# A change to a kernel

A Trainium2 kernel in raw Bass. Each change is traced through the code before it is run; then its result is given, and at the end why.

## The inputs

The reference program's inputs, by name, type and shape:

~~~text
L0_attn_X: float32 [2, 1024, 128]
L0_attn_Wq: float32 [8, 8]
L0_attn_Wk: float32 [8, 8]
L0_attn_Wv: float32 [8, 8]
L0_attn_Wo: float32 [128, 128]
L0_attn_bo: float32 [128]
L0_ffn_w_gate: float32 [128, 8]
L0_ffn_b_gate: float32 [8]
L0_ffn_W1: float32 [8, 128, 512]
L0_ffn_b1: float32 [8, 512]
L0_ffn_W2: float32 [8, 512, 128]
L0_ffn_b2: float32 [8, 128]
L1_attn_W_attn: float32 [128, 384]
L1_attn_b_attn: float32 [384]
L1_attn_W_proj: float32 [128, 128]
L1_attn_b_proj: float32 [128]
L1_attn_bias_table: float32 [32, 16]
L1_ffn_W_gate: float32 [128, 8]
L1_ffn_b_gate: float32 [8]
L1_ffn_W1: float32 [8, 128, 128]
L1_ffn_b1: float32 [8, 128]
L1_ffn_W2: float32 [8, 128, 128]
L1_ffn_b2: float32 [8, 128]
L2_attn_Wq: float32 [128, 128]
L2_attn_bq: float32 [128]
L2_attn_Wk: float32 [128, 128]
L2_attn_bk: float32 [128]
L2_attn_Wv: float32 [128, 128]
L2_attn_bv: float32 [128]
L2_attn_Wo: float32 [128, 128]
L2_attn_bo: float32 [128]
L2_ffn_w_gate: float32 [352, 128]
L2_ffn_w_up: float32 [352, 128]
L2_ffn_w_down: float32 [128, 352]
L3_attn_ln_w: float32 [128]
L3_attn_ln_b: float32 [128]
L3_attn_Wh: float32 [128, 512]
L3_attn_bh: float32 [512]
L3_attn_Wqk: float32 [128, 128]
L3_attn_bqk: float32 [128]
L3_attn_qk_w: float32 [4, 128]
L3_attn_qk_b: float32 [4, 128]
L3_attn_rel_table: float32 [32]
L3_attn_Wout: float32 [256, 128]
L3_attn_bout: float32 [128]
L3_ffn_attn_mask: bool [512, 512]
L3_ffn_Wg: float32 [128, 16]
L3_ffn_Wq: float32 [16, 128, 64]
L3_ffn_bq: float32 [16, 64]
L3_ffn_Wkv: float32 [16, 128, 128]
L3_ffn_bkv: float32 [16, 128]
L3_ffn_Wo: float32 [16, 64, 128]
L3_ffn_bo: float32 [128]
L3_ffn_ln_g: float32 [128]
L3_ffn_ln_b: float32 [128]
~~~

## The kernel

This version passes the check below. Parts that the changes do not touch are left out, as marked.

~~~python
from contextlib import ExitStack
import numpy as np
import concourse.bass as bass
from concourse import mybir
F32 = mybir.dt.float32
BF16 = mybir.dt.bfloat16
I32 = mybir.dt.int32
ALU = mybir.AluOpType
ACT = mybir.ActivationFunctionType
AX = mybir.AxisListType
P = 128
BATCH = 2
SEQ = 1024
TOK = BATCH * SEQ
NT = TOK // P
BT = SEQ // P
HEADS = 16
HD = P // HEADS
PARTS = 3
PAIRS = ((0, 0), (0, 1), (1, 0), (1, 1), (0, 2), (2, 0))
NP_ = len(PAIRS)
ROWS = HD * NP_
SROWS = ROWS + 2
VW = 32
QUAD = 4
NQUAD = BATCH * HEADS // QUAD
LN_EPS = 1e-5
NEG = -1e30
BUCKETS = 32
NEAR = 2 * P
EXPERTS = 8
class Order:
    def __init__(self, nc, ctx, eng, name):
        self.eng, self.sem, self.n, self.base = eng, nc.alloc_semaphore(name), 0, None
    def done(self, ins):
        self.n += 1
        ins.then_inc(self.sem, 1)
    def settle(self):
        if self.base is None:
            self.eng.wait_ge(self.sem, self.n)
        else:
            self.eng.wait_ge(self.sem, self.base + self.n)
    def step(self, ins):
        self.done(ins)
        self.settle()
    def enter(self, index, per_turn):
        self.start, self.turn, self.base = self.n, per_turn, index * per_turn
    def leave(self, turns):
        assert self.n - self.start == self.turn, (self.n - self.start, self.turn)
        self.n, self.base = self.start + self.turn * turns, None
def rows_bcast(ap, parts):
    return ap.rearrange("(a n) -> a n", a=1).to_broadcast([parts, ap.shape[0]])
def column(ap):
    return ap.rearrange("(n a) -> n a", a=1)
def norm_phase(nc, S, name):
    with nc.cleanup_on_exit(), ExitStack() as ctx:
        sb = lambda n, s, d=F32: ctx.enter_context(nc.sbuf_tensor(f"{name}_{n}", s, d))
        sem = lambda n: nc.alloc_semaphore(f"{name}_{n}")
# ... lines 59 to 63 left out
        tp = ctx.enter_context(nc.psum_tensor(f"{name}_tp", [P, 4, 4, P], F32))
# ... lines 65 to 83 left out
        def _(act):
            act.wait_ge(var_ready, 1)
            nc.scalar.activation(std[:], mv[:, :, 1], ACT.Sqrt, bias=eps[:]).then_inc(std_ready, 1)
            for g in range(NT // 4):
                act.wait_ge(turned, g + 1)
                nc.scalar.copy(S.xnT[:, g * 512:(g + 1) * 512],
                               tp[:, g].rearrange("p a b -> p (a b)")).then_inc(copied, 1)
            act.wait_ge(copied, NT // 4)
        @block.tensor
        def _(pe):
            for g in range(NT // 4):
                pe.wait_ge(xn_ready, 4 * g + 4)
                for t in range(4 * g, 4 * g + 4):
                    last = nc.tensor.transpose(tp[:, g, t % 4, :], S.xn[:, t, :], S.ident[:])
                last.then_inc(turned, 1)
def split_phase(nc, S, name, layer):
    with nc.cleanup_on_exit(), ExitStack() as ctx:
        sb = lambda n, s, d=F32: ctx.enter_context(nc.sbuf_tensor(f"{name}_{n}", s, d))
        sem = lambda n: nc.alloc_semaphore(f"{name}_{n}")
# ... lines 103 to 106 left out
        ps = ctx.enter_context(nc.psum_tensor(f"{name}_ps", [P, 2, 2, 512], F32))
        pv = ctx.enter_context(nc.psum_tensor(f"{name}_pv", [P, 2, 512], F32))
# ... lines 109 to 169 left out
        def _(pool):
            nc.gpsimd.memset(S.vo[:, 1:, :], 0.0).then_inc(v_filled, 1)
            pool.wait_ge(v_filled, 1)
            nc.gpsimd.memset(v[:, :, :, :, HD:HD + 1], 1.0).then_inc(v_filled, 1)
        @block.sync
        def _(sp):
            for i, (b, side) in enumerate(jobs):
                sp.wait_ge(split, i + 1)
                for n, pair in enumerate(PAIRS):
                    sp.dma_start(S.stack[b, :, n, side, :], parts[:, i % 2, pair[side], :]
                                 ).then_inc(stored[i % 2], 16)
            for s in range(2):
                sp.wait_ge(stored[s], 16 * NP_ * (len(jobs) // 2))
def attention_phase(nc, S, name, causal, loads=(), weights=None):
    units = [(pr, qt, jj) for pr in range(2) for qt in range(BT) for jj in range(2)]
    uses = units[:2] + ["late"] + units[2:18] + ["turn"] + units[18:]
    USES = len(uses)
    LATE, TURN = uses.index("late"), uses.index("turn")
    LEAD = 8
    PAIR_END = [uses.index((pr, BT - 1, 1)) + 1 for pr in range(2)]
# ... lines 190 to 194 left out
    G = len(groups)
    STEPS = QUAD * G
    NE = 3
    A_DMA, B_DMA = (96, 144) if causal else (64, 80)
    assert USES % 2 == 0 and G % 2 == 0 and sum(share) == USES
    with nc.cleanup_on_exit(), ExitStack() as ctx:
        sb = lambda n, s, d=F32: ctx.enter_context(nc.sbuf_tensor(f"{name}_{n}", s, d))
        sem = lambda n: nc.alloc_semaphore(f"{name}_{n}")
# ... lines 203 to 213 left out
        mbank = ctx.enter_context(nc.psum_tensor(f"{name}_mbank", [P, 2, SEQ], F32))
        ebank = ctx.enter_context(nc.psum_tensor(f"{name}_ebank", [P, NE, 512], F32))
        acc = ctx.enter_context(nc.psum_tensor(f"{name}_acc", [P, 512], F32))
# ... lines 217 to 226 left out
        def _(sp):
            def load_a(q, pr):
                for jj in range(2):
                    for s, dst in enumerate((S.a_still[64 * jj:64 * jj + ROWS, pr, jj, :],
                                             S.a_moving[64 * jj:64 * jj + ROWS, pr, :])):
                        sp.dma_start(dst, a_src[pr, jj, s][bass.ds(q, 1)].rearrange("o r t -> (o r) t")
                                     ).then_inc(a_loaded[pr], 16)
                    if causal:
                        sp.dma_start(bias_a[:, 2 * pr + jj, :], S.hankel(q * QUAD + (2 * pr + jj), 0)
                                     ).then_inc(a_loaded[pr], 16)
            def load_b(q, buf):
                for jj in range(2):
                    for s, dst in enumerate((S.b_moving[64 * jj:64 * jj + ROWS, buf],
                                             S.b_still[64 * jj:64 * jj + ROWS, buf, :, jj, :])):
                        sp.dma_start(dst, b_src[jj, s][bass.ds(q, 1)].rearrange("o r pr t -> (o r) pr t")
                                     ).then_inc(b_loaded[buf], 16)
                sp.dma_start(slot_v[:, buf].rearrange("p j t c -> p (j t c)"),
                             S.vo[:, bass.ds(q + 1, 1), :].rearrange("p o c -> p (o c)")).then_inc(b_loaded[buf], 16)
                if causal:
                    for j in range(QUAD):
                        sp.dma_start(bias_b[:, buf, j], S.hankel(q * QUAD + j, None)).then_inc(b_loaded[buf], 16)
            def load_rows(pr, buf):
                for jj in range(2):
                    for i in range(2):
                        row = 64 * jj + ROWS + i
                        sp.dma_start(S.b_moving[row:row + 1, buf, pr, :],
                                     mparts[jj * BT:(jj + 1) * BT, pr, i, :]).then_inc(rows_loaded[pr], 16)
            def quad(q, buf, first=False, reuse=True, more=True):
                if not first:
                    sp.wait_ge(m_empty, q * USES + (LATE + 3))
                    load_rows(1, 1 - buf)
# ... lines 258 to 269 left out
            load_a(0, 1)
            quad(0, 0, first=True, reuse=False)
            quad(1, 1, reuse=False)
            with sp.Fori(1, NQUAD // 2 - 1) as i:
                quad(i * 2, 0)
                quad(i * 2 + 1, 1)
            quad(NQUAD - 2, 0)
            quad(NQUAD - 1, 1, more=False)
            sp.wait_ge(m_empty, NQUAD * USES + 3)
            load_rows(1, (NQUAD - 1) % 2)
        @block.gpsimd
        def _(pool):
            for dst, src in loads:
                pool.dma_start(dst, src).then_inc(late_loaded, 16)
            if loads:
                pool.wait_ge(late_loaded, 16 * len(loads))
        @block.tensor
        def _(pe):
            def transpose_maxima(index, bank, pr):
                pe.wait_ge(m_empty, index)
                nc.tensor.transpose(mbank[0:2 * BT, bank, 0:P], negmax[:, pr, :], S.ident[:]).then_inc(m_full, 1)
            def a_use(q, use):
                bank = use % 2
# ... lines 293 to 300 left out
                for h in range(2):
                    lo, hi = 512 * h, min(512 * (h + 1), width)
                    if lo >= hi:
                        continue
                    near = [kt for kt in (qt - 1, qt) if causal and 4 * h <= kt < 4 * h + 4]
                    last = nc.tensor.matmul(mbank[:, bank, lo:hi], S.a_still[:, pr, jj, qt * P:(qt + 1) * P],
                                            S.a_moving[:, pr, lo:hi], start=True, stop=not near)
                    for kt in near:
                        last = nc.tensor.matmul(mbank[:, bank, kt * P:(kt + 1) * P],
                                                bias_a[:, 2 * pr + jj, (qt - kt) * P:(qt - kt + 1) * P],
                                                S.anti[:], start=False, stop=kt == near[-1])
                last.then_inc(m_full, 1)
            def scores(q, g, j, buf):
# ... lines 314 to 319 left out
                step = q * STEPS + s
                pe.wait_ge(p_full, step + (NE if s == 0 and (STEPS - 1) % NE == 0 else 1))
                lo = lows[g]
                near = [qt for qt in (kt, kt + 1) if causal and 4 * h <= qt < 4 * h + 4]
                last = nc.tensor.matmul(ebank[:, s % NE, lo:512], S.b_still[:, buf, pr, jj, kt * P:(kt + 1) * P],
                                        S.b_moving[:, buf, pr, 512 * h + lo:512 * (h + 1)],
                                        start=True, stop=not near)
                if near:
                    a, b = (near[0] - kt) * P, (near[-1] + 1 - kt) * P
                    at = near[0] * P - 512 * h
                    for part in range(PARTS):
                        last = nc.tensor.matmul(ebank[:, s % NE, at:at + b - a], S.anti[:],
                                                bias_b[:, buf, j, part, a:b], start=False, stop=part == PARTS - 1)
                last.then_inc(e_full, 1)
            def values(q, g, buf):
                h, kt = groups[g]
                if kt == 0:
                    pe.wait_ge(acc_empty, q * 2 + (h + 1))
                pe.wait_ge(p_full, q * STEPS + (g * QUAD + QUAD + NE))
                lo = lows[g]
                for j in range(QUAD):
                    last = nc.tensor.matmul(acc[32 * j:32 * (j + 1), lo:512], slot_v[:, buf, j, kt, :],
                                            probs[:, g % 2, j, lo:512], start=kt == 0,
                                            stop=g + 1 == G or groups[g + 1][0] != h)
                last.then_inc(p_empty, 1)
            def turn(q, buf, half, ahead, after):
                pe.wait_ge(b_loaded[buf], half * B_DMA + B_DMA)
                use = LEAD
                for g in range(G):
# ... lines 349 to 351 left out
                    def some(i):
                        for n in todo[cut[i]:cut[i + 1]]:
                            if n < USES and ahead:
                                a_use(q + 1, n)
                            elif n >= USES and after:
                                a_use(q + 2, n - USES)
                    scores(q, g, 0, buf)
# ... lines 359 to 366 left out
                values(q, G - 1, buf)
            pe.sem_inc(p_empty, 2)
            pe.wait_ge(zeroed, 1)
            for use in range(USES):
                a_use(0, use)
            for use in range(LEAD):
                a_use(1, use)
            with pe.Fori(0, NQUAD // 2 - 1) as i:
                turn(i * 2, 0, i, True, True)
                turn(i * 2 + 1, 1, i, True, True)
            turn(NQUAD - 2, 0, NQUAD // 2 - 1, True, False)
            transpose_maxima(NQUAD * USES + 2, 0, 1)
            turn(NQUAD - 1, 1, NQUAD // 2 - 1, False, False)
        @block.scalar
        def _(act):
            act.sem_inc(p_full, NE)
            act.sem_inc(acc_empty, 1)
            def copy_out(u, h):
                end = max(g for g in range(G) if groups[g][0] == h)
                act.wait_ge(p_empty, u * G + (end + 3))
                nc.scalar.copy(S.vo[:, bass.ds(u, 1), 512 * h:512 * (h + 1)].rearrange("p o q -> p (o q)"),
                               acc[:]).then_inc(acc_empty, 1)
            with act.Fori(0, NQUAD) as u:
                for g, (h, kt) in enumerate(groups):
                    act.wait_ge(p_empty, u * G + (g + 1))
                    for j in range(QUAD):
                        s = g * QUAD + j
                        act.wait_ge(e_full, u * STEPS + (s + 1))
                        if h == 1 and kt == 0 and j == 3:
                            copy_out(u, 0)
                        nc.scalar.activation(probs[:, g % 2, j, lows[g]:512], ebank[:, s % NE, lows[g]:512],
# ... lines 398 to 400 left out
        def _(dve):
            dve.sem_inc(m_empty, 2)
            nc.vector.memset(negmax[:], 0.0).then_inc(zeroed, 1)
            dve.wait_ge(zeroed, 1)
            def split(index, number, loads, bank, pr):
                dve.wait_ge(m_full, index)
                if loads is not None:
                    dve.wait_ge(rows_loaded[pr], loads)
                src = mbank[0:2 * BT, bank, 0:P]
                nc.vector.tensor_copy(mparts[:, pr, 0, :], src).then_inc(part_ready, 1)
                dve.wait_ge(part_ready, number)
                nc.vector.tensor_tensor(mparts[:, pr, 1, :], src, mparts[:, pr, 0, :],
                                        ALU.subtract).then_inc(m_empty, 1)
            def quad(q, loaded, earlier):
                for use, what in enumerate(uses):
# ... lines 416 to 420 left out
                    else:
# ... lines 422 to 424 left out
                        nc.vector.tensor_reduce(negmax[:, pr, at:at + 1],
                                                mbank[:, use % 2, 0:(qt + 1) * P if causal else SEQ],
                                                AX.X, ALU.max, negate=True).then_inc(m_empty, 1)
            quad(0, False, False)
            quad(1, True, False)
            with dve.Fori(2, NQUAD) as u:
                quad(u, True, True)
            split(NQUAD * USES + 1, NQUAD * 2 + 1, NQUAD * 64 - 64, 0, 1)
# ... lines 433 to 437 left out
def project_phase(nc, S, name, w, bias, linear=None):
    BQ = HEADS // QUAD
    with nc.cleanup_on_exit(), ExitStack() as ctx:
        sb = lambda n, s, d=F32: ctx.enter_context(nc.sbuf_tensor(f"{name}_{n}", s, d))
        sem = lambda n: nc.alloc_semaphore(f"{name}_{n}")
# ... lines 443 to 447 left out
        op = ctx.enter_context(nc.psum_tensor(f"{name}_op", [P, 2, 512], F32))
        tp = ctx.enter_context(nc.psum_tensor(f"{name}_tp", [P, 2, 512], F32))
        pr = ctx.enter_context(nc.psum_tensor(f"{name}_pr", [P, 2, 512], F32))
# ... lines 451 to 455 left out
        def _(pe):
            for i in range(NT + 2):
                if i < NT:
# ... lines 459 to 463 left out
                    for q in range(0 if linear else BQ):
                        last = nc.tensor.transpose(
                            op[:, i % 2, q * P:(q + 1) * P],
                            S.vo[:, i // BT * BQ + q, i % BT * P:(i % BT + 1) * P], S.ident[:])
                    last.then_inc(o_turned, 1)
                t = i - 1
                if 0 <= t < NT:
                    pe.wait_ge(y_ready, t + 1)
                    if t >= 2:
                        pe.wait_ge(copied, t - 1)
                    nc.tensor.transpose(tp[:, t % 2, 0:P], y[:, t % 2, :], S.ident[:]).then_inc(y_turned, 1)
                t = i - 2
                if t >= 0:
# ... lines 477 to 511 left out
        def _(act):
            for t in range(NT):
                act.wait_ge(y_turned, t + 1)
                if t >= 2:
                    act.wait_ge(product, t - 1)
                nc.scalar.copy(yT[:, t % 2, :], tp[:, t % 2, 0:P]).then_inc(copied, 1)
            act.wait_ge(copied, NT)
def moe_phase(nc, S, name, top, w_gate, gate_bias, w1, b1, w2, b2):
    MC = w2.shape[2]
    CH = 512
    HB = 4
    E = EXPERTS
    with nc.cleanup_on_exit(), ExitStack() as ctx:
        sb = lambda n, s, d=F32: ctx.enter_context(nc.sbuf_tensor(f"{name}_{n}", s, d))
        sem = lambda n: nc.alloc_semaphore(f"{name}_{n}")
        logit, expo, tie, pick, left, pick2, w = (
            sb(n, [P, NT, E]) for n in ("logit", "expo", "tie", "pick", "left", "pick2", "w"))
        mx = sb("mx", [P, 8, NT])
        wT = sb("wT", [P, P])
        wE = sb("wE", [E, TOK])
        wb = sb("wb", [P, 4, CH])
        hid = sb("hid", [P, 2, MC, CH])
        prod = sb("prod", [P, 2, CH])
        total = S.vo[:, 0:TOK // SEQ, :].rearrange("p q s -> p (q s)")
        gp = ctx.enter_context(nc.psum_tensor(f"{name}_gp", [P, 512], F32))
        hp = ctx.enter_context(nc.psum_tensor(f"{name}_hp", [P, HB, 512], F32))
        yp = ctx.enter_context(nc.psum_tensor(f"{name}_yp", [P, 2, 512], F32))
        wb_loaded = [sem(f"wb_loaded{i}") for i in range(4)]
        gated, shifted, exped, w_ready, w_turned, wT_ready, w_stored, wE_loaded, b2_full, h_full, h_done, y_full, y_empty, summed, summed_start, turned, added = (
            sem(n) for n in ("gated", "shifted", "exped", "w_ready", "w_turned", "wT_ready", "w_stored",
                             "wE_loaded", "b2_full", "h_full", "h_done", "y_full", "y_empty", "summed",
                             "summed_start", "turned", "added"))
        block = ctx.enter_context(nc.Block())
        @block.tensor
        def _(pe):
            for t in range(NT):
                last = nc.tensor.matmul(gp[:, t * E:(t + 1) * E], S.xnT[:, t * P:(t + 1) * P], w_gate,
                                        start=True, stop=True)
            last.then_inc(gated, 1)
            pe.sem_inc(y_full, 2)
            def hidden(c, e):
                for m in range(MC):
                    k = e * MC + m
                    pe.wait_ge(h_done, c * (E * MC) + (k + 1))
                    nc.tensor.matmul(hp[:, k % HB, :], w1[:, e, m * P:(m + 1) * P],
                                     S.xnT[:, bass.ds(c * CH, CH)], start=True, stop=True).then_inc(h_full, 1)
            def output(c, e):
                pe.wait_ge(h_done, c * (E * MC) + (e + 1) * MC + HB)
                pe.wait_ge(y_empty, c * E + (e + 1))
                for m in range(MC):
                    last = nc.tensor.matmul(yp[:, e % 2, :], w2[:, e, m, :], hid[:, e % 2, m, :],
                                            start=m == 0, stop=m == MC - 1)
                last.then_inc(y_full, 1)
            pe.wait_ge(w_ready, 1)
            nc.tensor.transpose(yp[:, 0, 0:P], w[:].rearrange("p t e -> p (t e)"), S.ident[:]
                                ).then_inc(w_turned, 1)
            pe.wait_ge(wT_ready, 1)
            with pe.Fori(0, TOK // CH) as c:
                hidden(c, 0)
                for e in range(E):
                    if e + 1 < E:
                        hidden(c, e + 1)
                    output(c, e)
            pe.wait_ge(wE_loaded, 16)
            pe.wait_ge(h_done, TOK // CH * E * MC + HB)
            pe.wait_ge(summed, E * (TOK // CH))
            for t in range(NT):
                if t >= HB:
                    pe.wait_ge(added, t - HB + 1)
                nc.tensor.matmul(hp[:, t % HB, 0:P], wE[:, t * P:(t + 1) * P], b2, start=True, stop=False)
                nc.tensor.matmul(hp[:, t % HB, 0:P], total[:, t * P:(t + 1) * P], S.ident[:],
                                 start=False, stop=True).then_inc(turned, 1)
        @block.scalar
        def _(act):
            if top == 1:
                act.wait_ge(shifted, 1)
                nc.scalar.activation(expo[:], logit[:], ACT.Exp).then_inc(exped, 1)
            act.sem_inc(h_done, HB)
            with act.Fori(0, TOK // CH) as c:
                for e in range(E):
                    act.wait_ge(y_full, c * E + (e + 1))
                    for m in range(MC):
                        k = e * MC + m
                        act.wait_ge(h_full, c * (E * MC) + (k + 1))
                        nc.scalar.activation(hid[:, e % 2, m, :], hp[:, k % HB, :], ACT.Relu,
                                             bias=b1[:, k:k + 1]).then_inc(h_done, 1)
        @block.sync
        def _(sp):
            sp.wait_ge(wT_ready, 1)
            sp.dma_start(S.w_dram.rearrange("e (t p) -> t e p", p=P), wT[:]).then_inc(w_stored, 16)
            sp.wait_ge(w_stored, 16)
            sp.dma_start(wE[:], S.w_dram).then_inc(wE_loaded, 16)
            def load_wb(c, e):
                sp.dma_start(wb[:, e % 4, :], S.w_dram[e:e + 1, bass.ds(c * CH, CH)].to_broadcast([P, CH])
                             ).then_inc(wb_loaded[e % 4], 16)
            for e in range(4):
                load_wb(0, e)
            def turn(c, more):
                for e in range(E):
                    if e < 4 or more:
                        sp.wait_ge(y_empty, c * E + (e + 3))
                        load_wb(c + (e + 4) // E, (e + 4) % E)
            with sp.Fori(0, TOK // CH - 1) as c:
                turn(c, True)
            turn(TOK // CH - 1, False)
        @block.vector
        def _(dve):
            own = Order(nc, ctx, dve, f"{name}_dve")
            logit3 = logit[:]
            def row_max(i, src):
                own.step(nc.vector.tensor_reduce(mx[:, i, :], src[:], AX.X, ALU.max))
                return mx[:, i, :].unsqueeze(2).to_broadcast([P, NT, E])
            def best(i, src, out):
                m = row_max(i, src)
                own.step(nc.vector.tensor_tensor(tie[:], src[:], m, ALU.is_ge))
                own.step(nc.vector.tensor_tensor(tie[:], tie[:], S.falling[:].unsqueeze(1).to_broadcast([P, NT, E]),
                                                 ALU.mult))
                m = row_max(i + 1, tie)
                own.step(nc.vector.tensor_tensor(out[:], tie[:], m, ALU.is_equal))
            dve.wait_ge(gated, 1)
            own.step(nc.vector.tensor_tensor(logit3, gp[:, 0:NT * E].rearrange("p (t e) -> p t e", e=E),
                                             gate_bias.unsqueeze(1).to_broadcast([P, NT, E]), ALU.add))
            if top == 1:
                m = row_max(0, logit)
                nc.vector.tensor_tensor(logit3, logit3, m, ALU.subtract).then_inc(shifted, 1)
                dve.wait_ge(exped, 1)
                best(1, expo, pick)
                own.step(nc.vector.tensor_reduce(mx[:, 3, :], expo[:], AX.X, ALU.add))
                own.step(nc.vector.reciprocal(mx[:, 4, :], mx[:, 3, :]))
                own.step(nc.vector.tensor_tensor(left[:], expo[:],
                                                 mx[:, 4, :].unsqueeze(2).to_broadcast([P, NT, E]), ALU.mult))
                nc.vector.tensor_tensor(w[:], left[:], pick[:], ALU.mult).then_inc(w_ready, 1)
            else:
                best(0, logit, pick)
                own.step(nc.vector.scalar_tensor_tensor(left[:], pick[:], -3e38, logit3, ALU.mult, ALU.add))
                best(2, left, pick2)
                own.step(nc.vector.tensor_tensor(pick[:], pick[:], pick2[:], ALU.add))
                nc.vector.tensor_tensor(w[:], logit3, pick[:], ALU.mult).then_inc(w_ready, 1)
            dve.wait_ge(w_turned, 1)
            nc.vector.tensor_copy(wT[:], yp[:, 0, 0:P]).then_inc(wT_ready, 1)
            nc.vector.memset(total, 0.0).then_inc(summed_start, 1)
            dve.wait_ge(summed_start, 1)
            dve.sem_inc(y_empty, 2)
            with dve.Fori(0, TOK // CH) as c:
                for e in range(E):
                    dve.wait_ge(y_full, c * E + (e + 3))
                    dve.wait_ge(wb_loaded[e % 4], c * 32 + (16 + 16 * (e // 4)))
                    nc.vector.tensor_tensor(prod[:, e % 2, :], yp[:, e % 2, :], wb[:, e % 4, :],
                                            ALU.mult).then_inc(y_empty, 1)
                    dve.wait_ge(y_empty, c * E + (e + 3))
                    if e:
                        dve.wait_ge(summed, c * E + e)
                    part = total[:, bass.ds(c * CH, CH)]
                    nc.vector.tensor_tensor(part, part, prod[:, e % 2, :], ALU.add).then_inc(summed, 1)
            for t in range(NT):
                dve.wait_ge(turned, t + 1)
                nc.vector.tensor_tensor(S.x[:, t, :], hp[:, t % HB, 0:P], S.x[:, t, :], ALU.add).then_inc(added, 1)
def linear_phase(nc, S, name, qT, state):
    with nc.cleanup_on_exit(), ExitStack() as ctx:
        sb = lambda n, s, d=F32: ctx.enter_context(nc.sbuf_tensor(f"{name}_{n}", s, d))
        sem = lambda n: nc.alloc_semaphore(f"{name}_{n}")
        z = sb("z", [P, 2, 512])
        low = sb("low", [P, 2, 512])
        expo = sb("expo", [P, 2, 512])
        k = sb("k", [P, NT, P])
        v = sb("v", [P, NT, P + 1])
        ps = ctx.enter_context(nc.psum_tensor(f"{name}_ps", [P, 2, 512], F32))
        pv = ctx.enter_context(nc.psum_tensor(f"{name}_pv", [P, 2, 512], F32))
        kv = ctx.enter_context(nc.psum_tensor(f"{name}_kv", [P, 2, 512], F32))
        proj, z_ready, low_ready, exp_ready, act_ready, v_proj, v_ready, kv_ready = (
            sem(n) for n in ("proj", "z_ready", "low_ready", "exp_ready", "act_ready", "v_proj", "v_ready",
                             "kv_ready"))
        G = NT // 4
        block = ctx.enter_context(nc.Block())
        @block.tensor
        def _(pe):
            for i in range(2 * G):
                if i >= 2:
                    pe.wait_ge(z_ready, i - 1)
                g = i % G
                if i < G:
# ... lines 693 to 716 left out
        def _(act):
            for i in range(2 * G):
                act.wait_ge(low_ready, i + 1)
                if i >= 2:
                    act.wait_ge(act_ready, i - 1)
                nc.scalar.activation(expo[:, i % 2, :], low[:, i % 2, :], ACT.Exp).then_inc(exp_ready, 1)
# ... lines 723 to 741 left out
            def back(i):
                dve.wait_ge(exp_ready, i + 1)
                g = i % G
                dst = (qT[:, g * 512:(g + 1) * 512] if i < G
                       else k[:, 4 * g:4 * g + 4, :].rearrange("p t c -> p (t c)"))
                nc.vector.scalar_tensor_tensor(dst, z[:, i % 2, :], 0.0, expo[:, i % 2, :], ALU.max,
                                               ALU.add).then_inc(act_ready, 1)
# ... lines 749 to 766 left out
def fp4_steps(nc, own, src, out, blocks, tmp):
    V = nc.vector
# ... lines 769 to 783 left out
def fp4_phase(nc, S, name):
    F = 352
    FC = [(0, P), (P, P), (2 * P, F - 2 * P)]
    XC = 2
    G = 2
    NG = NT // G
    with nc.cleanup_on_exit(), ExitStack() as ctx:
        sb = lambda n, s, d=F32: ctx.enter_context(nc.sbuf_tensor(f"{name}_{n}", s, d))
        sem = lambda n: nc.alloc_semaphore(f"{name}_{n}")
# ... lines 793 to 795 left out
        xq = sb("xq", [P, NT * P])
        xqT = sb("xqT", [P, TOK])
        sil = sb("sil", [P, 2, F])
        h = sb("h", [P, 2, G * F])
# ... lines 800 to 803 left out
        ps = ctx.enter_context(nc.psum_tensor(f"{name}_ps", [P, 2, 2, 512], F32))
        tp = ctx.enter_context(nc.psum_tensor(f"{name}_tp", [P, 2, 512], F32))
        po = ctx.enter_context(nc.psum_tensor(f"{name}_po", [P, 2, 512], F32))
# ... lines 807 to 811 left out
        def _(pe):
            for i in range(2):
                for j in range(3):
                    last = nc.tensor.transpose(tp[:, i, j * P:(j + 1) * P], wq[:, (3 * i + j) * P:(3 * i + j + 1) * P],
                                               S.ident[:])
                last.then_inc(turned, 1)
            pe.wait_ge(copied, 1)
            for j, (at, w) in enumerate(FC):
                last = nc.tensor.transpose(tp[0:w, 0, j * P:(j + 1) * P], wq[:, 6 * P + at:6 * P + at + w], S.ident[:])
            last.then_inc(turned, 1)
            for i in range(NT // 4):
                pe.wait_ge(x_ready, i * XC // (NT // 4) + 1)
                pe.wait_ge(copied, i + 2)
                for t in range(4):
                    last = nc.tensor.transpose(tp[:, (i + 1) % 2, t * P:(t + 1) * P],
                                               xq[:, (4 * i + t) * P:(4 * i + t + 1) * P], S.ident[:])
                last.then_inc(turned, 1)
            pe.wait_ge(copied, 3 + NT // 4)
            for i in range(NT + 2 * G):
# ... lines 831 to 838 left out
                if t >= 0:
# ... lines 840 to 842 left out
                    for j, (at, w) in enumerate(FC):
                        o = (t % G) * F + at
                        last = nc.tensor.transpose(tp[0:w, t % 2, j * P:(j + 1) * P],
                                                   hq[:, t // G % 2, o:o + w], S.ident[:])
                    last.then_inc(h_turned, 1)
                    pe.wait_ge(h_copied, t + 1)
# ... lines 849 to 890 left out
            def add(t):
                dve.wait_ge(down, t + 1)
                nc.vector.tensor_tensor(S.x[:, t, :], po[:, t % 2, 0:P], S.x[:, t, :], ALU.add).then_inc(added, 1)
# ... lines 894 to 909 left out
GROUP = 32
HIDDEN = 2 * P
def renorm_phase(nc, S, name):
    with nc.cleanup_on_exit(), ExitStack() as ctx:
        sb = lambda n, s, d=F32: ctx.enter_context(nc.sbuf_tensor(f"{name}_{n}", s, d))
        sem = lambda n: nc.alloc_semaphore(f"{name}_{n}")
# ... lines 916 to 923 left out
        tp = ctx.enter_context(nc.psum_tensor(f"{name}_tp", [P, 4, 4, P], F32))
# ... lines 925 to 954 left out
        def _(pool):
            for g in range(NT // 4):
                s = slice(4 * g, 4 * g + 4)
                pool.wait_ge(z_ready, 4 * g + 4)
                for i, op in ((2, ALU.mult), (3, ALU.add), (4, ALU.add)):
                    src = z[:, s] if i == 2 else zg[:, s]
                    nc.gpsimd.tensor_tensor(zg[:, s], src, row(i), op).then_inc(side, 1)
                    pool.wait_ge(side, 3 * g + i - 1)
        @block.scalar
        def _(act):
            act.wait_ge(var_ready, 1)
            nc.scalar.activation(std[:], mv[:, :, 1], ACT.Sqrt, bias=eps[:]).then_inc(std_ready, 1)
            for g in range(NT // 4):
                act.wait_ge(turned, g + 1)
                nc.scalar.copy(S.xnT[:, g * 512:(g + 1) * 512],
                               tp[:, g].rearrange("p a b -> p (a b)")).then_inc(copied, 1)
            act.wait_ge(copied, NT // 4)
        @block.tensor
        def _(pe):
            for g in range(NT // 4):
                pe.wait_ge(zw_ready, g + 1)
                for t in range(4):
                    last = nc.tensor.transpose(tp[:, g, t, :], zw[:, 4 * g + t, :], S.ident[:])
                last.then_inc(turned, 1)
def gau_phase(nc, S, name):
    with nc.cleanup_on_exit(), ExitStack() as ctx:
        sb = lambda n, s, d=F32: ctx.enter_context(nc.sbuf_tensor(f"{name}_{n}", s, d))
        sem = lambda n: nc.alloc_semaphore(f"{name}_{n}")
        pre = sb("pre", [P, 2, 512])
        hv = sb("hv", [P, NT, 4 * P])
        qk = sb("qk", [P, 2, 512])
        quad_q, lin_q, quad_k, lin_k = (sb(n, [P, TOK]) for n in ("quad_q", "lin_q", "quad_k", "lin_k"))
        lin_kt = sb("lin_kt", [P, NT, P])
        sim = sb("sim", [P, 2, P])
# ... lines 989 to 997 left out
        ps = ctx.enter_context(nc.psum_tensor(f"{name}_ps", [P, 2, 512], F32))
        pa = ctx.enter_context(nc.psum_tensor(f"{name}_pa", [P, 2, 512], F32))
        pst = ctx.enter_context(nc.psum_tensor(f"{name}_pst", [P, 512], F32))
        po = ctx.enter_context(nc.psum_tensor(f"{name}_po", [P, 512], F32))
        pg = ctx.enter_context(nc.psum_tensor(f"{name}_pg", [P, 2, 512], F32))
# ... lines 1003 to 1009 left out
        G = NT // 4
# ... lines 1011 to 1013 left out
        def _(sp):
            sp.wait_ge(row_ready, 1)
            sp.dma_start(S.row3_dram, row[:]).then_inc(row_stored, 16)
            sp.wait_ge(row_stored, 16)
            sp.dma_start(b_rev[:], bass.AP(S.row3_dram.tensor, 0, [[1, P], [1, P]])).then_inc(rev_loaded, 16)
        @block.tensor
        def _(pe):
# ... lines 1021 to 1036 left out
            for g in range(G):
                if g >= 2:
                    pe.wait_ge(kt_ready, g - 1)
                for t in range(4):
                    last = nc.tensor.transpose(pg[:, g % 2, t * P:(t + 1) * P],
                                               lin_k[:, (4 * g + t) * P:(4 * g + t + 1) * P], S.ident[:])
                last.then_inc(kt_full, 1)
            pe.wait_ge(kt_ready, G)
            pe.wait_ge(hv_ready, NT)
            def square(t):
                if t >= 2:
                    pe.wait_ge(a_ready, t - 1)
                c = slice(t * P, (t + 1) * P)
                nc.tensor.matmul(pa[:, t % 2, 0:P], quad_k[:, c], quad_q[:, c], start=True, stop=True)
                nc.tensor.matmul(pa[:, t % 2, P:2 * P], lin_k[:, c], lin_q[:, c], start=True,
                                 stop=True).then_inc(a_full, 1)
            def out(t):
# ... lines 1054 to 1066 left out
                if not b0:
                    n = t - t // BT
                    pe.wait_ge(st_ready, n)
                    nc.tensor.matmul(po[:, 0:HIDDEN], lin_q[:, t * P:(t + 1) * P], state[:, (n - 1) % 2, :],
                                     start=False, stop=True).then_inc(o_full, 1)
            def project(t):
                pe.wait_ge(gated_ready, t + 1)
# ... lines 1074 to 1076 left out
                for j in range(2):
                    last = nc.tensor.transpose(pg[:, t % 2, j * P:(j + 1) * P], gated[:, t % 2, j * P:(j + 1) * P],
                                               S.ident[:])
                last.then_inc(g_full, 1)
                pe.wait_ge(gT_ready, t + 1)
# ... lines 1082 to 1094 left out
        def _(act):
# ... lines 1096 to 1108 left out
            for t in range(NT + 1):
                if t < NT and t % BT < BT - 1:
                    n = t - t // BT
                    act.wait_ge(st_full, n + 1)
# ... lines 1113 to 1139 left out
            def weights(t):
                s = t % 2
                dve.wait_ge(a_full, t + 1)
                own.done(nc.vector.tensor_tensor(sim[:, s, :], pa[:, s, 0:P], biasT[:], ALU.add))
                own.step(nc.vector.tensor_tensor(lin[:, s, :], pa[:, s, P:2 * P], S.lin_mask[:], ALU.mult))
                own.step(nc.vector.scalar_tensor_tensor(sq[:, s, :], sim[:, s, :], 0.0, sim[:, s, :], ALU.max,
                                                        ALU.mult))
                if t >= 2:
                    dve.wait_ge(o_full, t - 1)
                nc.vector.tensor_tensor(amat[:, s, :], sq[:, s, :], lin[:, s, :], ALU.add).then_inc(a_ready, 1)
            def add(t):
                dve.wait_ge(p_full, t + 1)
                nc.vector.tensor_tensor(S.x[:, t, :], pg[:, t % 2, HIDDEN:HIDDEN + P], S.x[:, t, :],
                                        ALU.add).then_inc(added, 1)
# ... lines 1154 to 1165 left out
def buckets():
    dist = np.arange(-(P - 1), NEAR + 1)
    bucket = bucket_of(dist)
    table = np.zeros((BUCKETS + 1, len(dist)), np.float32)
    table[bucket, np.arange(len(dist))] = 1.0
    table[BUCKETS - 1] -= 1.0
    table[:, dist < 0] = 0.0
    table[BUCKETS, dist < 0] = NEG
    return table
def bucket_of(dist):
    half = BUCKETS // 2
    far = half + (np.log(np.maximum(dist, 1).astype(np.float32) / np.float32(half)) / np.float32(np.log(8.0))
                  * half).astype(np.int32)
    return np.where(dist < half, np.maximum(dist, 0), np.minimum(far, BUCKETS - 1))
def buckets3():
    table = np.zeros((BUCKETS, 2 * P), np.float32)
    dist = np.arange(2 * P) - (P - 1)
    table[bucket_of(dist), np.arange(2 * P)] = np.float32(np.sqrt(P))
    return table
def group_masks():
    i = np.arange(P)
    same = (i[:, None] // GROUP == i[None, :] // GROUP) & (i[:, None] <= i[None, :])
    earlier = i[:, None] // GROUP < i[None, :] // GROUP
    quad = np.stack([same.astype(np.float32), np.where(same, 0.0, NEG).astype(np.float32)], axis=1)
    return np.ascontiguousarray(quad), earlier.astype(np.float32)
class Store:
    pass
def setup_phase(nc, S, I):
    with nc.cleanup_on_exit(), ExitStack() as ctx:
        sb = lambda n, s, d=F32: ctx.enter_context(nc.sbuf_tensor(f"setup_{n}", s, d))
        sem = lambda n: nc.alloc_semaphore(f"setup_{n}")
# ... lines 1197 to 1207 left out
        ps = ctx.enter_context(nc.psum_tensor("setup_ps", [P, 8, 512], F32))
        consts, first, blocks, blocked, rest, zeroed, ones_set, ones_loaded, turned, copied, stored, rel_ready = (
            sem(n) for n in ("consts", "first", "blocks", "blocked", "rest", "zeroed", "ones_set",
                             "ones_loaded", "turned", "copied", "stored", "rel"))
        block = ctx.enter_context(nc.Block())
        W = P + NEAR
# ... lines 1214 to 1264 left out
        S.late = late
        @block.sync
        def _(sp):
            sp.dma_start(S.ident[:], I["ident"]).then_inc(consts, 16)
            sp.dma_start(S.anti32[:], I["anti"]).then_inc(consts, 16)
            sp.dma_start(table[:], I["buckets"]).then_inc(consts, 16)
            sp.dma_start(rel[0:BUCKETS, :], I["L1_attn_bias_table"]).then_inc(consts, 16)
            sp.dma_start(S.x[:], I["L0_attn_X"].rearrange("b (t p) c -> p (b t) c", p=P)).then_inc(first, 16)
            for i, n in enumerate(small_names):
                sp.dma_start(tall[:, i, :], bass.AP(I[n].tensor, I[n].offset, [[0, HEADS], [HD, HD], [1, HD]])
# ... lines 1275 to 1278 left out
            sp.wait_ge(blocks, 48)
            sp.wait_ge(first, 16)
            sp.wait_ge(rest, 16 * len(early))
            sp.wait_ge(rel_ready, 6)
# ... lines 1283 to 1286 left out
        def _(pool):
            nc.gpsimd.memset(ones_row[:], 1.0).then_inc(ones_set, 1)
            for t in (S.a_still, S.a_moving, S.b_moving):
                nc.gpsimd.memset(t[:], 0.0)
        @block.scalar
        def _(act):
            act.wait_ge(ones_set, 1)
            act.wait_ge(zeroed, 1)
            for jj in range(2):
                for buf in range(2):
                    for pr in range(2):
                        act.dma_start(S.b_still[64 * jj + ROWS:64 * jj + SROWS, buf, pr, jj, :],
                                      ones_row[:]).then_inc(ones_loaded, 16)
            act.wait_ge(ones_loaded, 16 * 8)
# ... lines 1301 to 1340 left out
        def _(pe):
# ... lines 1342 to 1346 left out
            for i in range(3):
                nc.tensor.transpose(ps[:, 1 + i, 0:P], small[:, i, :], S.ident[:])
            for i in range(4):
                last = nc.tensor.transpose(ps[:, 4 + i, 0:P], wo[:, i, :], S.ident[:])
            last.then_inc(turned, 1)
            pe.wait_ge(rel_ready, 2)
            nc.tensor.transpose(ps[:, 0, 0:P], wo[:, 4, :], S.ident[:])
            nc.tensor.transpose(ps[:, 0, 2 * P:2 * P + 8], aff_rows[:], S.ident[0:8, 0:8])
            nc.tensor.transpose(ps[:, 0, P:P + 5 * EXPERTS], b1[:], S.ident[0:5 * EXPERTS, 0:5 * EXPERTS]
                                ).then_inc(turned, 1)
def network(nc, I, out, layers=(0, 1, 2, 3)):
    with ExitStack() as ctx:
        sb = lambda n, s, d=F32: ctx.enter_context(nc.sbuf_tensor(n, s, d))
        S = Store()
        S.x = sb("x", [P, NT, P])
        S.xn = sb("xn", [P, NT, P])
        S.xnT = sb("xnT", [P, TOK])
        S.ident = sb("ident", [P, P])
        S.anti32 = sb("anti32", [P, P])
        S.anti = sb("anti", [P, P], BF16)
        S.b_row = sb("b_row", [P, 6, P])
        S.b2col = sb("b2col", [P, 1])
        S.same_head = sb("same_head", [P, P])
        S.head_of = sb("head_of", [P, HEADS])
        S.wfp = sb("wfp", [P, 6 * P + 352])
        S.bqk_raw = sb("bqk_raw", [P, 2])
        S.bqk = sb("bqk", [P, 2])
        S.wt0 = sb("wt0", [P, 3, P])
        S.wot = sb("wot", [P, 4, P])
        S.wot4 = sb("wot4", [P, P])
        S.gate_w = sb("gate_w", [P, 2, EXPERTS])
        S.gate_b = sb("gate_b", [P, 2, EXPERTS])
        S.falling = sb("falling", [P, EXPERTS])
        S.b1 = sb("b1", [P, 5 * EXPERTS])
        S.b2_0 = sb("b2_0", [EXPERTS, P])
        S.b2_1 = sb("b2_1", [EXPERTS, P])
        S.w_dram = nc.dram_tensor("w_rows", (EXPERTS, TOK), F32).ap()
        S.quad_mask = sb("quad_mask", [P, 2, P])
        S.lin_mask = sb("lin_mask", [P, P])
        S.table3 = sb("table3", [BUCKETS, 2 * P])
        S.rel3 = sb("rel3", [BUCKETS, 1])
        S.wh3 = sb("wh3", [P, 4 * P])
        S.wqk3 = sb("wqk3", [P, P])
        S.wo3 = sb("wo3", [P, 2, P])
        S.bh3 = sb("bh3", [P, 4 * P])
        S.col3 = sb("col3", [P, 1])
        S.row3 = sb("row3", [P, 5, P])
        S.aff3 = sb("aff3", [P, 8])
        S.row3_dram = nc.dram_tensor("row3_dram", (1, 2 * P), F32).ap()
        S.bv = S.b_row[:, 2, :]
        stack = nc.dram_tensor("stack", (BATCH, P, NP_, 2, SEQ), BF16)
        S.trow = nc.dram_tensor("trow", (BATCH * HEADS, PARTS, P + NEAR), BF16)
        S.stack = stack.ap()
        S.stack_heads = S.stack.rearrange("b (h d) n s t -> (b h) (d n) (s t)", h=HEADS)
        def hankel(n, part):
            at = S.trow.ap()[bass.ds(n, 1)].offset
            W = P + NEAR
            if part is None:
                return bass.AP(S.trow, at, [[1, P], [W, PARTS], [1, NEAR]])
            return bass.AP(S.trow, at, [[1, P], [1, NEAR]])
        S.hankel = hankel
        first_half = ctx.enter_context(ExitStack())
        early = lambda n, s, d=F32: first_half.enter_context(nc.sbuf_tensor(n, s, d))
        S.vo = early("vo", [P, NQUAD + 1, SEQ])
        S.a_still = early("a_still", [P, 2, 2, SEQ], BF16)
        S.a_moving = early("a_moving", [P, 2, SEQ], BF16)
        S.b_still = early("b_still", [P, 2, 2, 2, SEQ], BF16)
        S.b_moving = early("b_moving", [P, 2, 2, SEQ], BF16)
        S.wa1 = early("wa1", [P, 3 * P])
        S.wp1 = early("wp1", [P, P])
        S.w1_0 = early("w1_0", [P, EXPERTS, 4 * P])
        S.w2_0 = early("w2_0", [P, EXPERTS, 4, P])
        S.w1_1 = early("w1_1", [P, EXPERTS, P])
        S.w2_1 = early("w2_1", [P, EXPERTS, 1, P])
        S.wqk = [[S.wt0[:, 0, :], S.wt0[:, 1, :]], [S.wa1[:, 0:P], S.wa1[:, P:2 * P]]]
        S.wv = [S.wt0[:, 2, :], S.wa1[:, 2 * P:3 * P]]
        setup_phase(nc, S, I)
        if 0 in layers:
            norm_phase(nc, S, "n0")
            split_phase(nc, S, "s0", 0)
            attention_phase(nc, S, "a0", False, S.late)
            project_phase(nc, S, "p0", S.wot[:, 0, :], S.b_row[:, 0, :])
            moe_phase(nc, S, "m0", 1, S.gate_w[:, 0, :], S.gate_b[:, 0, :], S.w1_0, S.b1[:, 0:4 * EXPERTS],
# ... lines 1430 to 1438 left out
        if 2 in layers:
            norm_phase(nc, S, "n2")
            with nc.sbuf_tensor("q2T", [P, TOK], F32) as qT, nc.sbuf_tensor("state", [P, BATCH, P + HEADS], F32) as st:
# ... lines 1442 to 1448 left out
        with nc.semaphore("written") as written, nc.Block() as block:
            @block.sync
            def _(sp):
                sp.dma_start(out.rearrange("b (t p) c -> p (b t) c", p=P), S.x[:]).then_inc(written, 16)
                sp.wait_ge(written, 16)
LAYERS = (0, 1, 2, 3)
def kernel(**inputs):
    import concourse.bacc as bacc
    from concourse.bass_utils import run_bass_kernel_spmd
    nc = bacc.Bacc("TRN2", target_bir_lowering=False, num_devices=1)
    arrays, args = {}, {}
    given = dict(inputs)
    given.pop("L3_ffn_attn_mask")
    given["ident"] = np.eye(P, dtype=np.float32)
    given["anti"] = np.ascontiguousarray(np.eye(P, dtype=np.float32)[::-1])
    given["buckets"] = buckets()
# ... lines 1465 to 1468 left out
    for name, value in given.items():
        a = np.ascontiguousarray(value)
        arrays[f"in_{name}"] = a
        args[name] = nc.dram_tensor(f"in_{name}", a.shape, mybir.dt.from_np(a.dtype), kind="ExternalInput").ap()
    out = nc.dram_tensor("out_x", (BATCH, SEQ, P), F32, kind="ExternalOutput").ap()
# ... lines 1474 to 1477 left out
~~~

## The check

Each version is built for the chip and then run in the instruction-level simulator with its race detector on. The run must end, and the outputs must be finite and agree with the reference within bounds. A version can fail by a data race, a semaphore race, a deadlock, NaN or inf, wrong values, a read of memory that it has not written, or a refusal by the build. The simulator fills memory that was never written with NaN and refuses most reads of bytes that still belong to an earlier tile.

## Change 1, to the kernel above

~~~diff
--- before.py
+++ after.py
@@ -562,16 +562,19 @@
                     last = nc.tensor.matmul(yp[:, e % 2, :], w2[:, e, m, :], hid[:, e % 2, m, :],
                                             start=m == 0, stop=m == MC - 1)
                 last.then_inc(y_full, 1)
-            pe.wait_ge(w_ready, 1)
-            nc.tensor.transpose(yp[:, 0, 0:P], w[:].rearrange("p t e -> p (t e)"), S.ident[:]
-                                ).then_inc(w_turned, 1)
-            pe.wait_ge(wT_ready, 1)
-            with pe.Fori(0, TOK // CH) as c:
+            def chunk(c, first=False):
                 hidden(c, 0)
                 for e in range(E):
                     if e + 1 < E:
                         hidden(c, e + 1)
                     output(c, e)
+                    if first and e == 0:
+                        pe.wait_ge(w_ready, 1)
+                        nc.tensor.transpose(gp[:, P:2 * P], w[:].rearrange("p t e -> p (t e)"), S.ident[:]
+                                            ).then_inc(w_turned, 1)
+            chunk(0, True)
+            with pe.Fori(1, TOK // CH) as c:
+                chunk(c)
             pe.wait_ge(wE_loaded, 16)
             pe.wait_ge(h_done, TOK // CH * E * MC + HB)
             pe.wait_ge(summed, E * (TOK // CH))
@@ -648,7 +651,7 @@
                 own.step(nc.vector.tensor_tensor(pick[:], pick[:], pick2[:], ALU.add))
                 nc.vector.tensor_tensor(w[:], logit3, pick[:], ALU.mult).then_inc(w_ready, 1)
             dve.wait_ge(w_turned, 1)
-            nc.vector.tensor_copy(wT[:], yp[:, 0, 0:P]).then_inc(wT_ready, 1)
+            nc.vector.tensor_copy(wT[:], gp[:, P:2 * P]).then_inc(wT_ready, 1)
             nc.vector.memset(total, 0.0).then_inc(summed_start, 1)
             dve.wait_ge(summed_start, 1)
             dve.sem_inc(y_empty, 2)
~~~

### Trace

1. The diff, hunk by hunk.
- Hunk 1, PE stream of `moe_phase`: the lines `pe.wait_ge(w_ready, 1)`, the transpose into `yp[:, 0, 0:P]` and `pe.wait_ge(wT_ready, 1)` leave their place before the loop. The loop body becomes `chunk(c, first)`. Chunk 0 is peeled and `Fori` runs from 1 to 3. The `w_ready` wait and the transpose now come after `output(0, 0)` and write `gp[:, P:2 * P]`. The `wT_ready` wait does not come back. Touched: `gp`, `yp` bank 0, `w`, `w_ready`, `w_turned`, `wT_ready`, and through the new order `y_empty`, `y_full`, `h_done`, `h_full`.
- Hunk 2, DVE stream: the copy into `wT` reads `gp[:, P:2 * P]` instead of `yp[:, 0, 0:P]`.

2. Constants. `TOK // CH` = 4 and E = 8, HB = 4. `network` calls the first `moe_phase`, "m0", with `S.w1_0` and a `b1` slice of `4 * EXPERTS` columns. `S.w2_0` is `[P, EXPERTS, 4, P]`, which gives MC = 4 for that layer. The rest of that call is left out. The lines of `moe_phase` that decide this change are all printed.

3. Is the new operand legal? `gp` is `[P, 512]` fp32, one bank. Columns 128 to 255 are bytes 512 to 1023, inside it. The gate logits occupy `gp[:, 0:NT * E]`, columns 0 to 127, so the two ranges are disjoint. PE writes PSUM and DVE reads it, both allowed. The transpose input is `[128, 128]` fp32, as before. No space is added. The build has nothing to refuse here.

4. Does the transpose collide with the DVE read of the logits in the same bank? The Trainium skill, "PSUM — Partial Sum Buffer", says two engines on one bank and quadrant collide even at disjoint columns. The read is the first `own.step(nc.vector.tensor_tensor(logit3, gp[:, 0:NT * E]...))`, and `step` waits for its completion. The instruction that raises `w_ready` comes after it, and the transpose stands behind `pe.wait_ge(w_ready, 1)`. The copy out stands behind `dve.wait_ge(w_turned, 1)`. Both accesses would be ordered, provided they are reached.

5. The new PE order for c = 0, run by hand with MC = 4.
- The 16 gate matmuls run and `gated` becomes 1. `pe.sem_inc(y_full, 2)` sets `y_full` = 2.
- `hidden(0, 0)`: k = 0..3 wait for `h_done` ≥ 1, 2, 3, 4. ACT runs `act.sem_inc(h_done, HB)` after the Exp, which waits for `shifted`. DVE raises `shifted` after `gated`, so `h_done` reaches 4. Four matmuls fill `hp` banks 0 to 3, and `h_full` = 4.
- ACT at e = 0 waits `y_full` ≥ 1, met by the 2. It runs four Relus and `h_done` climbs to 8.
- `hidden(0, 1)`: k = 4..7 wait for `h_done` ≥ 5..8, all met, so `h_full` = 8.
- ACT at e = 1 waits `y_full` ≥ 2, met. Four more Relus bring `h_done` to 12.
- `output(0, 0)`: `pe.wait_ge(h_done, 0 + 1 * 4 + 4)` asks for 8, met. Then `pe.wait_ge(y_empty, c * E + (e + 1))` asks for `y_empty` ≥ 1.

6. Who raises `y_empty`? Two lines do, both on DVE: `dve.sem_inc(y_empty, 2)` and the `.then_inc(y_empty, 1)` on the product inside the DVE loop. The SP stream only waits on it. In the DVE stream the order is:
- `dve.wait_ge(w_turned, 1)`
- `tensor_copy(wT[:], gp[:, P:2 * P])`
- `memset(total, 0.0)`
- `dve.wait_ge(summed_start, 1)`
- `dve.sem_inc(y_empty, 2)`

The first increment lies after the wait on `w_turned`, and hunk 2 does not move it. Until `w_turned` is 1, `y_empty` stays 0.

7. Who raises `w_turned`? Only the transpose, by `.then_inc(w_turned, 1)`. In `chunk(0, True)` it is written after `output(c, e)`, under `if first and e == 0`. The PE stream therefore holds, in this order: the wait for `y_empty` ≥ 1, the four matmuls into `yp[:, 0, :]`, the wait for `w_ready`, the transpose. Can the transpose pass the wait in front of it? The Trainium skill, "TensorE: Matmul & The Clock Gate", says only LDWEIGHTS is pulled ahead, that matmuls start and end in program order, and that a PE transpose is a matmul. It cannot run before the matmuls of `output(0, 0)`, and those need `y_empty` ≥ 1.

8. The cycle, closed. PE waits for `y_empty` ≥ 1 before the transpose. DVE waits for `w_turned` ≥ 1 before `sem_inc(y_empty, 2)`. Neither line can be passed. In the old order the transpose came before the loop, so `w_turned` rose first and `y_empty` was primed before `output(0, 0)` asked for it. The other streams stop too:
- ACT at e = 2 waits `y_full` ≥ 3, and the value stays 2 because `output(0, 0)` never increments it.
- SP stops at `sp.wait_ge(wT_ready, 1)`.

The state at rest is `gated` = 1, `w_ready` = 1, `h_full` = 8, `h_done` = 12, `y_full` = 2, `y_empty` = 0, `w_turned` = 0. With MC = 1 the same wait for `y_empty` ≥ 1 stands in front of the transpose, so the cycle does not depend on the layer.

9. Is there a race before the stop? The work that now runs earlier is `hidden(0, 0)` and `hidden(0, 1)`, alongside the DVE gating.
- They read `w1` and `S.xnT`. The gate matmuls of this phase already read `S.xnT`, and nothing in the printed `moe_phase` writes either tensor.
- `hp` banks 0 to 3 are rewritten at k = 4..7 only after `h_done` ≥ 5..8, which marks the completion of the Relu that read the same bank.
- DVE meanwhile touches `gp` and its SBUF tiles, a different bank from `hp`.
- `hid[:, 0]` and `hid[:, 1]` are each written once and not yet read.
- `h_done` is raised by ACT alone, priming first and Relus after, in the same order as before. The waits name the same values.

No unordered pair turns up on the way to the stop.

10. The removed `pe.wait_ge(wT_ready, 1)`. It kept the first matmul into `yp` bank 0 behind the DVE copy out of that bank. The copy now reads `gp`, so `yp` no longer needs that guard. No later PE write to `gp` is printed in this phase. The removal alone is harmless.

11. Middle and last trips. `Fori(1, 4)` gives c = 1, 2, 3 with unchanged formulas. At c = 2, e = 0 the waits are `h_done` ≥ 72 and `y_empty` ≥ 17. At c = 3, e = 7 they are 96 + 32 + 4 = 132, equal to the closing `TOK // CH * E * MC + HB`, and `y_empty` ≥ 32. The counts agree, but these trips are never entered.

12. Weighing. The operands are legal, the `gp` accesses are guarded by `w_ready` and `w_turned`, and nothing races before `output(0, 0)`. The cycle of steps 5 to 8 between `pe.wait_ge(y_empty, 1)` and `dve.wait_ge(w_turned, 1)` holds on every schedule, and it is met in the first `moe_phase`. The forecast is a deadlock there, with no output written.

Verdict before the run: it deadlocks (chance of passing: 2 in 100).

### Result

The version deadlocked.

~~~text
DeadlockException: Deadlock detected!
simulate(): machine quiescent with 41 timeline(s) still parked — deadlock:
  core 0 I-3644: parked on SemWait { wait: SyncWait { sync_type: semaphore, id: 116, ant_name: Some("m0_y_empty"), wait_mode: sem_ge_imm, wait_value: Some(1), wait_reg: None }, receive_overhead_ns: 29 }
  core 0 I-4054: parked on SemWait { wait: SyncWait { sync_type: semaphore, id: 115, ant_name: Some("m0_y_full"), wait_mode: sem_ge_reg, wait_value: None, wait_reg: Some("Activation_tmp_4050") }, receive_overhead_ns: 4 }
  core 0 I-4169: parked on SemWait { wait: SyncWait { sync_type: semaphore, id: 109, ant_name: Some("m0_wT_ready"), wait_mode: sem_ge_imm, wait_value: Some(1), wait_reg: None }, receive_overhead_ns: 0 }
  core 0 I-4288: parked on SemWait { wait: SyncWait { sync_type: semaphore, id: 108, ant_name: Some("m0_w_turned"), wait_mode: sem_ge_imm, wait_value: Some(1), wait_reg: None }, receive_overhead_ns: 7 }
[cut]
~~~

## Trying a fix

Step 8 found this cycle: the message's I-3644 is PE at `m0_y_empty` 1, I-4288 is DVE at `m0_w_turned` 1. The repair must prime `y_empty` before that DVE wait; moving the priming keeps the transpose after `output(0, 0)`.

~~~diff
--- before.py
+++ after.py
@@ -651,9 +651,9 @@
                 own.step(nc.vector.tensor_tensor(pick[:], pick[:], pick2[:], ALU.add))
                 nc.vector.tensor_tensor(w[:], logit3, pick[:], ALU.mult).then_inc(w_ready, 1)
+            dve.sem_inc(y_empty, 2)
             dve.wait_ge(w_turned, 1)
             nc.vector.tensor_copy(wT[:], gp[:, P:2 * P]).then_inc(wT_ready, 1)
             nc.vector.memset(total, 0.0).then_inc(summed_start, 1)
             dve.wait_ge(summed_start, 1)
-            dve.sem_inc(y_empty, 2)
             with dve.Fori(0, TOK // CH) as c:
                 for e in range(E):
~~~

`output(0, 0)` now finds `y_empty` = 2, so PE reaches the transpose and `w_turned` rises. The early priming frees both `yp` banks before the copy into `wT`, but that copy reads `gp`, so nothing in `yp` needs protection. `total` stays behind `summed_start` on DVE, and every count is unchanged. What remains is a fault in the peeled loop or in left-out code that the stop hid; that looks unlikely. Chance of passing: 93 in 100.

The patched version passed the check.

The run confirms that the cycle was the only fault the check meets; the patched version was not run on a chip. The patch cures it. It adds no wait and gives up no part of the change, since `output(0, 0)` still precedes the transpose. Another place to mend is PE: the `w_ready` wait and the transpose could stand between `hidden(0, 1)` and `output(0, 0)`, at the cost of the order that the change chose. That version was not run. The "must" of the try was therefore too strong: with the transpose before `output(0, 0)`, the priming need not come before the DVE wait.

## Why change 1 failed

The rule comes from the code: a wait is met only if its increment can be reached. In the original kernel the priming line stood at the same place, but the transpose preceded the loop, so `w_turned` rose before any `output` call.

A chip would hang too (not run): the Trainium skill, "Debugging Trainium Hangs", names unsatisfiable semaphore waits as a cause of hangs.

The trace in hindsight. The forecast of the trace was right, and steps 6 to 8 decided it.

The recount agrees: `h_full` = 8 and `h_done` = 4 + 8 = 12 at rest, 72 and 17 at c = 2, 132 and 32 at the last trip. MC = 4 in step 2 was inferred from the shape of `S.w2_0`, since that argument of the call is left out; step 8 showed that the cycle does not depend on it.

The patched version keeps the `gp` transpose and the removal of the `wT_ready` wait, so the check accepts what steps 4 and 10 cleared. It also enters the trips of step 11, whose counts agreed. The trace named no second fault, and the run shows none.

To carry over. When a change moves an instruction that raises a semaphore to a later place in its engine's stream, list each wait it now stands behind and find which increments bring the semaphore of that wait to its count, priming `sem_inc` lines included. If the count cannot be reached without an increment that lies behind a wait on the moved instruction, directly or through waits on other engines, the streams block each other.
